# A change to a kernel

A Trainium2 kernel in raw Bass. Each change is traced through the code before it is run; then its result is given, and at the end why.

## The inputs

From the reference program:

~~~python
kernel_name = 'mk_xattn_ffn_d4_seqx_r8_3420c0'
~~~

The reference program's inputs, by name, type and shape:

~~~text
x: float32 [4, 256, 256]
ctx_512: float32 [4, 64, 64]
L0_xattn_Wq: float32 [256, 256]
L0_xattn_Wkv_expand: float32 [512, 64]
L0_xattn_Wout: float32 [256, 256]
L0_ffn_wg: float32 [256, 8]
L0_ffn_W: float32 [8, 256, 256]
L0_ffn_b: float32 [8, 256]
L1_xattn_Wq: float32 [2048, 256]
L1_xattn_w_kc_q: float32 [16, 128, 192]
L1_xattn_w_kc_kv: float32 [16, 128, 64]
L1_xattn_W_qr: float32 [16, 192, 64]
L1_xattn_W_kr: float32 [16, 64, 64]
L1_xattn_Wo: float32 [256, 2048]
L1_ffn_w_gate_up: float32 [2048, 256]
L1_ffn_w_proj: float32 [256, 1024]
L2_xattn_Wq: float32 [2048, 256]
L2_xattn_w_kc_q: float32 [16, 128, 192]
L2_xattn_w_kc_kv: float32 [16, 128, 64]
L2_xattn_W_qr: float32 [16, 192, 64]
L2_xattn_W_kr: float32 [16, 64, 64]
L2_xattn_Wo: float32 [256, 2048]
L2_ffn_router_w: float32 [8, 256]
L2_ffn_gate_up_proj: float32 [8, 256, 1024]
L2_ffn_down_proj: float32 [8, 512, 256]
L2_ffn_shared_gate_w: float32 [256, 512]
L2_ffn_shared_up_w: float32 [256, 512]
L2_ffn_shared_down_w: float32 [512, 256]
L3_xattn_Wq: float32 [2048, 256]
L3_xattn_w_kc_q: float32 [16, 128, 192]
L3_xattn_w_kc_kv: float32 [16, 128, 64]
L3_xattn_W_qr: float32 [16, 192, 64]
L3_xattn_W_kr: float32 [16, 64, 64]
L3_xattn_Wo: float32 [256, 2048]
L3_ffn_gate_w: float32 [64, 256]
L3_ffn_gate_bias: float32 [64]
L3_ffn_w_up_shared: float32 [256, 512]
L3_ffn_w_down_shared: float32 [512, 256]
L3_ffn_w1_experts: float32 [64, 256, 128]
L3_ffn_w2_experts: float32 [64, 128, 256]
~~~

## The kernel

This version passes the check below. Parts that the changes do not touch are left out, as marked.

~~~python
from contextlib import ExitStack
from dataclasses import dataclass
import numpy as np
import concourse.bass as bass
from concourse import mybir
ALU = mybir.AluOpType
ACT = mybir.ActivationFunctionType
F32 = mybir.dt.float32
BF16 = mybir.dt.bfloat16
AX_X = mybir.AxisListType.X
P = 128
NB, SEQ, D = 4, 256, 256
TOK = NB * SEQ
# ... lines 14 to 16 left out
HP = NH // 2
# ... lines 18 to 31 left out
class Semaphores:
# ... lines 33 to 37 left out
    def retire(self):
        old, self.used, self.ctx = Retired(self.used, self.ctx), [], ExitStack()
        return old
# ... lines 41 to 602 left out
        self.G, self.val, self.chosen, self.at, self.top, self.slot = G, val, chosen, at, top, slot
# ... lines 604 to 678 left out
def latent(nc, L, a, G, u, B, ps, S, PV, xn, XT, val, old=None, banks_free=None, add_row=None, early=None, tri16=None, ones16=None, const=None):
# ... lines 680 to 698 left out
    before = G.pair_loads
# ... lines 700 to 720 left out
    def sync(sp):
# ... lines 722 to 724 left out
        if old is not None:
            old.clear(sp)
# ... lines 727 to 731 left out
    def tensor(pe):
# ... lines 733 to 844 left out
        def attend(t):
# ... lines 846 to 849 left out
            for j in range(HP):
                mm = nc.tensor.matmul(o_ps[:, 0:D], pT[:, t % 2, j, :], PV[:, t // 2, j, :], start=j == 0, stop=j == HP - 1)
# ... lines 852 to 859 left out
        def rate(t):
            pe.wait_ge(XT_ready, t + 1)
            E_ = val.shape[2]
            for c in range(KC):
                mm = nc.tensor.matmul(x_ps[:, 0:E_], XT[:, c, t * P:(t + 1) * P], G.router[L][:, c, :], start=c == 0, stop=c == KC - 1)
# ... lines 865 to 921 left out
    def scalar(act):
# ... lines 923 to 959 left out
        for t in range(NT + 1):
# ... lines 961 to 973 left out
            if live(t - 1):
                act.wait_ge(n_turned, t)
                nc.scalar.copy(XT[:, :, (t - 1) * P:t * P], turned(x_ps)).then_inc(XT_ready, 1)
# ... lines 977 to 1006 left out
    def vector(dve):
# ... lines 1008 to 1039 left out
        def keep_folded(j):
            dve.wait_ge(pv_made, j + 1)
            nc.vector.tensor_copy(PV[:, :, j, :].rearrange("p (m r) o -> p r m o", r=2),
# ... lines 1043 to 1111 left out
def latent_layer(nc, L, a, G, S, PV, xn, XT, val, old):
    with Mem(nc, f"lat{L}") as u:
# ... lines 1114 to 1117 left out
        own = latent(nc, L, a, G, u, B, ps, S, PV, xn, XT, val, old)
# ... lines 1119 to 1124 left out
def attend_and_feed(nc, G, SC, PV, XT, qw, ready):
    FC, STEPS, HALF = 8, 16, NT // 2
    FIRST = 7
    SLOTS = NT + 4
    wg = qw[:, 0:8].rearrange("p c (k g f) -> p c k g f", k=KC, g=2)
    wd = qw[:, 8:12].rearrange("p c x -> p (c x)").rearrange("p (c o) -> p c o", o=D)
    with Mem(nc, "af1") as u:
        mx = u.sb("mx", [P, NT, NH])
        pT = u.sb("pT", [P, 2, HP, P])
        x1 = u.sb("x1", [P, 2, D])
        small = u.sb("small", [P, NT, 9])
        sg = u.sb("sg", [P, BANK])
        hid = u.sb("hid", [P, 2, BANK])
        sq = u.sb("sq", [P, 2, BANK])
        squares = u.sb("squares", [P, 2, BANK])
        ones = u.sb("ones", [P, 1])
        inv = u.sb("inv", [P, NT])
        ps = u.ps("ps", [P, 8, BANK])
        p_ps = ps[:, 0:2].rearrange("p b (j x) -> p (b j) x", x=P)
        a_ps, x_ps, g_ps = ps[:, 2], ps[:, 3], ps[:, 4:6]
        o_ps = [ps[:, 6:8].rearrange("p b (t o) -> p (b t) o", o=D), ps[:, 0:2].rearrange("p b (t o) -> p (b t) o", o=D)]
        rms_ps = x_ps[:, D:D + NT]
        names = ("shifted", "exped", "totalled", "probs", "p_turned", "pT_ready", "attended", "added", "stat", "inverted", "normed",
                 "x_turned", "XT_ready")
        (shifted, exped, totalled, probs, p_turned, pT_ready, attended, added, stat, inverted, normed, x_turned, XT_ready) = (
            u.sem(n) for n in names)
        names = ("made", "silued", "gated", "squared", "sqd", "folded", "cleared", "rms_made", "rms_scaled", "rms_raised", "fed")
        made, silued, gated, squared, sqd, folded, cleared, rms_made, rms_scaled, rms_raised, fed = (u.sem(n) for n in names)
        def live(t):
            return 0 <= t < NT
        def fresh(t):
            return ready <= t < NT
        def step_of(j):
            return j - FIRST
        def wide(v):
            return v.unsqueeze(2).to_broadcast([P, NH, HL])
        with nc.Block() as block:
            @block.tensor
            def _(pe):
                def turn_p(t):
                    need(pe, probs, t + 1 - ready)
                    need(pe, pT_ready, t)
                    for j in range(HP):
                        mm = nc.tensor.transpose(p_ps[:, j, :], SC[:, t, 2 * j:2 * j + 2, :].rearrange("p h l -> p (h l)"), G.ident[:])
                    mm.then_inc(p_turned, 1)
                def attend(t):
                    pe.wait_ge(pT_ready, t + 1)
                    need(pe, added, t)
                    for j in range(HP):
                        mm = nc.tensor.matmul(a_ps[:, 0:D], pT[:, t % 2, j, :], PV[:, t // 2, j, :], start=j == 0, stop=j == HP - 1)
                    mm.then_inc(attended, 1)
                def turn_x(t):
                    pe.wait_ge(normed, t + 1)
                    need(pe, XT_ready, t)
                    for c in range(KC):
                        mm = nc.tensor.transpose(x_ps[:, c * P:(c + 1) * P], x1[:, t % 2, c * P:(c + 1) * P], G.ident[:])
                    mm.then_inc(x_turned, 1)
                def make(s):
                    c, h = s % FC, s // FC
                    if c == 0:
                        pe.wait_ge(XT_ready, HALF * (h + 1))
                    need(pe, gated, s)
                    for g in range(2):
                        for k in range(KC):
                            mm = nc.tensor.matmul(g_ps[:, g, :], wg[:, c, k, g, :], XT[:, k, h * BANK:(h + 1) * BANK], start=k == 0, stop=k == KC - 1)
                    mm.then_inc(made, 1)
                def fold(s):
                    c, h = s % FC, s // FC
                    pe.wait_ge(gated, s + 1)
                    if s == FC:
                        pe.wait_ge(pT_ready, NT)
                    for t in range(HALF):
                        mm = nc.tensor.matmul(o_ps[h][:, t, :], hid[:, s % 2, t * P:(t + 1) * P], wd[:, c, :],
                                              start=c == 0 and t % 2 == 0, stop=c == FC - 1, skip_group_check=True)
                    mm.then_inc(folded, 1)
                def sum_squares(h):
                    pe.wait_ge(sqd, FC * (h + 1))
                    pe.wait_ge(cleared, 1)
                    pe.wait_ge(XT_ready, NT)
                    for t in range(HALF):
                        mm = nc.tensor.matmul(rms_ps[:, HALF * h + t:HALF * h + t + 1], squares[:, h, t * P:(t + 1) * P], ones[:], start=True, stop=True)
                    mm.then_inc(rms_made, 1)
                def feed(s):
                    if s < STEPS:
                        make(s)
                    if 0 < s <= STEPS:
                        fold(s - 1)
                    if s == FC + 1:
                        sum_squares(0)
                for j in range(2, SLOTS):
                    if live(j - 2):
                        turn_p(j - 2)
                    if live(j - 4):
                        turn_x(j - 4)
                    if live(j - 2):
                        attend(j - 2)
                    if step_of(j) >= 0:
                        feed(step_of(j))
                for s in range(step_of(SLOTS), STEPS + 1):
                    feed(s)
                sum_squares(1)
            @block.scalar
            def _(act):
                def silu(s):
                    act.wait_ge(made, s + 1)
                    need(act, gated, s)
                    nc.scalar.activation(sg[:], g_ps[:, 0, :], ACT.Silu).then_inc(silued, 1)
                def square(s):
                    act.wait_ge(gated, s + 1)
                    need(act, sqd, s - 1)
                    nc.scalar.activation(sq[:, s % 2, :], hid[:, s % 2, :], ACT.Square).then_inc(squared, 1)
                for j in range(2, SLOTS):
                    if live(j - 2):
                        t = j - 2
                        act.wait_ge(p_turned, t + 1)
                        need(act, attended, t - 1)
                        nc.scalar.copy(pT[:, t % 2], p_ps).then_inc(pT_ready, 1)
                    if fresh(j):
                        act.wait_ge(shifted, j + 1 - ready)
                        nc.scalar.activation(SC[:, j], SC[:, j], ACT.Exp).then_inc(exped, 1)
                    if live(j - 4):
                        t = j - 4
                        act.wait_ge(x_turned, t + 1)
                        nc.scalar.copy(XT[:, :, t * P:(t + 1) * P], x_ps[:, 0:D].rearrange("p (c x) -> p c x", c=KC)).then_inc(XT_ready, 1)
                    if step_of(j) >= 0:
                        silu(step_of(j))
                        square(step_of(j))
                for s in range(step_of(SLOTS), STEPS):
                    silu(s)
                    square(s)
            @block.gpsimd
            def _(pool):
                link = Chain(pool)
                def raise_half(h):
                    pool.wait_ge(rms_scaled, h + 1)
                    part = inv[:, HALF * h:HALF * (h + 1)]
                    nc.gpsimd.tensor_tensor(part, part, G.power[:, 0:1].to_broadcast([P, HALF]), ALU.pow).then_inc(rms_raised, 1)
                for j in range(2, SLOTS):
                    if fresh(j - 1):
                        t = j - 1
                        pool.wait_ge(totalled, t + 1 - ready)
                        nc.gpsimd.tensor_tensor(SC[:, t], SC[:, t], wide(mx[:, t, :]), ALU.mult).then_inc(probs, 1)
                    if live(j - 3):
                        t = j - 3
                        pool.wait_ge(stat, t + 1)
                        inverse_std(nc, link, small[:, t, :], G.power).then_inc(inverted, 1)
                raise_half(0)
                raise_half(1)
            @block.vector
            def _(dve):
                link = Chain(dve)
                def gate(s):
                    dve.wait_ge(silued, s + 1)
                    need(dve, folded, s - 1)
                    need(dve, squared, s - 1)
                    nc.vector.tensor_tensor(hid[:, s % 2, :], sg[:], g_ps[:, 1, :], ALU.mult).then_inc(gated, 1)
                def add_square(s):
                    h = s // FC
                    dve.wait_ge(squared, s + 1)
                    if s % FC == 0:
                        nc.vector.tensor_copy(squares[:, h, :], sq[:, s % 2, :]).then_inc(sqd, 1)
                    else:
                        dve.wait_ge(sqd, s)
                        nc.vector.tensor_tensor(squares[:, h, :], squares[:, h, :], sq[:, s % 2, :], ALU.add).then_inc(sqd, 1)
                def scale_half(h):
                    dve.wait_ge(rms_made, h + 1)
                    part = slice(HALF * h, HALF * (h + 1))
                    nc.vector.tensor_scalar(inv[:, part], rms_ps[:, part], 1.0 / 1024, float(np.finfo(np.float32).eps), ALU.mult, ALU.add).then_inc(rms_scaled, 1)
                def add_half(h):
                    dve.wait_ge(rms_raised, h + 1)
                    dve.wait_ge(folded, FC * (h + 1))
                    for t in range(HALF * h, HALF * (h + 1)):
                        nc.vector.scalar_tensor_tensor(out=G.X[:, t, :], in0=o_ps[h][:, t % HALF, :], scalar=inv[:, t:t + 1], in1=G.X[:, t, :],
                                                       op0=ALU.mult, op1=ALU.add).then_inc(fed, 1)
                def feed(s):
                    if s < STEPS:
                        gate(s)
                    if 0 < s <= STEPS:
                        add_square(s - 1)
                    if s == FC + 2:
                        scale_half(0)
                    if s == FC + 3:
                        add_half(0)
                nc.vector.memset(ones[:], 1.0).then_inc(cleared, 1)
                for j in range(2, SLOTS):
                    if fresh(j):
                        shift(nc, dve, SC, mx, j).then_inc(shifted, 1)
                    if live(j - 4):
                        t = j - 4
                        dve.wait_ge(inverted, t + 1)
                        need(dve, x_turned, t - 1)
                        normalise(nc, G.X[:, t, :], x1[:, t % 2, :], small[:, t, :]).then_inc(normed, 1)
                    if fresh(j - 1):
                        dve.wait_ge(exped, j - ready)
                        sums(nc, dve, SC, mx, j - 1).then_inc(totalled, 1)
                    if live(j - 3):
                        t = j - 3
                        dve.wait_ge(attended, t + 1)
                        nc.vector.tensor_tensor(G.X[:, t, :], G.X[:, t, :], a_ps[:, 0:D], ALU.add).then_inc(added, 1)
                        dve.wait_ge(added, t + 1)
                        norm_stats(nc, link, G.X[:, t, :], small[:, t, :]).then_inc(stat, 1)
                    if step_of(j) >= 0:
                        feed(step_of(j))
                for s in range(step_of(SLOTS), STEPS + 1):
                    feed(s)
                scale_half(1)
                add_half(1)
                dve.wait_ge(fed, NT)
def shift(nc, dve, SC, mx, t):
    nc.vector.tensor_reduce(mx[:, t, :], SC[:, t], AX_X, ALU.max)
    dve.drain()
    return nc.vector.tensor_tensor(SC[:, t], SC[:, t], mx[:, t, :].unsqueeze(2).to_broadcast([P, NH, HL]), ALU.subtract)
def sums(nc, dve, SC, mx, t):
    nc.vector.tensor_reduce(mx[:, t, :], SC[:, t], AX_X, ALU.add)
    dve.drain()
    return nc.vector.reciprocal(mx[:, t, :], mx[:, t, :])
class FirstFold:
    def __init__(self, m, G):
        flat = G.pairs[:].rearrange("p a x -> p (a x)")
        self.wa, self.wkr = flat[:, 0:CW[-1]], flat[:, CW[-1]:CW[-1] + 2 * P]
        self.PV = m.sb("PV", [P, NB, HP, D])
        self.M = m.sb("M", [P, 2, KC, 2, 4 * 96])
        self.krT = m.sb("krT", [P, 3, NB * HL])
        self.Nw = m.sb("Nw", [P, 2, D])
        self.W2 = [m.sb("W2", [P, 3, 2, NB, 2, HL])]
        self.tab = m.sb("tab", [P, 3, 4, SEQ])
CW = [0, 1024, 1792, 2048, 3072, 3840]
def fold_piece(nc, G, F, aux, i, wa, wkr):
    wq = wa[:, CW[0]:CW[1]].rearrange("k (h i) -> k h i", h=4)
    kcq = wa[:, CW[1]:CW[2]].rearrange("k (h q) -> k h q", h=4)
    kv = wa[:, CW[2]:CW[3]].rearrange("k (h d) -> k h d", h=4)
    wo = wa[:, CW[3]:CW[4]].rearrange("k (h o) -> k h o", h=4)
    qr = wa[:, CW[4]:CW[5]].rearrange("r (c u x) -> r c u x", c=3, u=2)
    def keys(c):
        p0 = wkr[c].start_partition()
        return nc.tensor.matmul(aux[:, 0, c % 2 * 256:(c % 2 + 1) * 256], wkr[c], G.kT[p0:p0 + DC, :], start=True, stop=True)
    if i < 4:
        for ic in range(KC):
            mm = nc.tensor.matmul(aux[:, 0, ic * 192:(ic + 1) * 192], wq[:, i, ic * P:(ic + 1) * P], kcq[:, i], start=True, stop=True)
    elif i == 4:
        keys(0)
        mm = keys(1)
    elif i == 5:
        keys(2)
        for h in range(4):
            half = 64 * (h % 2)
            mm = nc.tensor.matmul(aux[half:half + 64, 1, (h // 2) * D:(h // 2 + 1) * D], kv[:, h], wo[:, h], start=True, stop=True)
    elif i < 9:
        c = i - 6
        for x in range(2):
            for e in range(2):
                mm = nc.tensor.matmul(aux[:, e, x * 256:(x + 1) * 256], qr[64 * e:64 * e + 64, c, x], F.krT[64 * e:64 * e + 64, c, :],
                                      start=True, stop=True)
    else:
        for m in range(NB // 2):
            for odd in range(2):
                for h in range(2):
                    b, to = 2 * m + odd, h ^ odd
                    mm = nc.tensor.matmul(aux[64 * to:64 * to + 64, odd, m * D:(m + 1) * D], G.kT[DC * h:DC * (h + 1), b * HL:(b + 1) * HL],
                                          F.Nw[DC * h:DC * (h + 1), i - 9], start=True, stop=True)
    return mm
def keep_folded_piece(nc, F, aux, g, i):
    if i < 4:
        return nc.scalar.copy(F.M[:, g % 2, :, :, i * 96:(i + 1) * 96], aux[:, 0, 0:384].rearrange("p (k u x) -> p k u x", k=KC, u=2))
    if i == 4:
        return nc.scalar.copy(F.krT[:, 0:2, :], aux[:, 0, :].rearrange("p (c l) -> p c l", c=2))
    if i == 5:
        nc.scalar.copy(F.krT[:, 2, :], aux[:, 0, 0:256])
# ... lines 1393 to 1405 left out
    return nc.scalar.copy(F.PV[:, :, 2 * g + i - 9, :].rearrange("p (m r) o -> p r m o", r=2), aux[:].rearrange("p r (m o) -> p r m o", m=2))
def roped_scores(nc, a, G, XT, SC, F, qw, begun, old):
    GROUPS, STEPS, PIECES, CHUNKS = 4, 6, 11, 12
    SLOTS = ((None, 0, 1), (2, 3, 4), (None, 5, 6), (7, 8, None), (None, 9, 10), (None, None, None))
    WHEN = [3 * (k // 2) + k % 2 for k in range(CHUNKS)]
    def pieces_before(n):
        return sum(p is not None for m in range(min(n, STEPS * (GROUPS - 1))) for p in SLOTS[m % STEPS])
    def chunks_begun(n):
        return sum(m <= n for m in WHEN)
    with Mem(nc, "fold1") as u:
# ... lines 1416 to 1439 left out
        names = ("w_loaded", "ones_set", "ready", "summed", "scaled", "marked", "quantised", "widened")
        w_loaded, ones_set, ready, summed, scaled, marked, quantised, widened = (u.sem(n) for n in names)
        with nc.Block() as block:
            @block.sync
            def _(sp):
                for g in range(1, GROUPS):
# ... lines 1446 to 1455 left out
                    if g == 1:
                        old.clear(sp)
# ... lines 1458 to 1460 left out
            def _(pe):
                def total(k):
# ... lines 1463 to 1467 left out
                    pe.wait_ge(ready, k + 1)
# ... lines 1469 to 1481 left out
                def project(g, st, x):
# ... lines 1483 to 1486 left out
                    for ic in range(KC):
                        mm = nc.tensor.matmul(q_ps[:, n % 2, x, :], F.M[:, g % 2, ic, x, c * P:(c + 1) * P],
                                              XT[:, ic, half * BANK:(half + 1) * BANK], start=ic == 0, stop=ic == KC - 1)
# ... lines 1490 to 1504 left out
                for g in range(GROUPS):
                    for st in range(STEPS):
                        n = g * STEPS + st
                        before, between, after = SLOTS[st] if g + 1 < GROUPS else (None, None, None)
# ... lines 1509 to 1522 left out
            def _(act):
                def start(k):
# ... lines 1525 to 1528 left out
                    link(nc.scalar.copy(wbf[:, k % 2, :], qw[:, k, :]))
                    if k:
                        act.wait_ge(summed, k)
                    nc.scalar.activation(ab[:], wbf[:, k % 2, :], ACT.Abs).then_inc(ready, 1)
                def widen(k):
                    act.wait_ge(quantised, k + 1)
                    nc.scalar.copy(qw[:, k, :], res[:]).then_inc(widened, 1)
# ... lines 1536 to 1538 left out
                def keep_scores(n):
                    g, half = n // 2, n % 2
                    act.wait_ge(scored, 3 * n + 3)
                    nc.scalar.copy(SC[:, 4 * half:4 * half + 4, 4 * g:4 * g + 4, :].rearrange("p t h l -> p t (h l)"), s_ps[:]).then_inc(sc_kept, 1)
                def exp(t):
                    act.wait_ge(shifted, t + 1)
                    nc.scalar.activation(SC[:, t], SC[:, t], ACT.Exp).then_inc(exped, 1)
                link = Chain(act)
                act.dma_start(qw[:, 0, :], a["L1_gu"][0, 0].rearrange("p k g f -> p (k g f)")).then_inc(first_loaded, 16)
                act.dma_start(qw[:, 1:8].rearrange("p c x -> p (c x)").rearrange("p (c x) -> p c x", c=7),
                              a["L1_gu"].rearrange("e c p k g f -> (e c) p (k g f)")[1:8].rearrange("c p x -> p c x")).then_inc(w_loaded, 16)
                act.dma_start(qw[:, 8:12].rearrange("p c x -> p (c x)").rearrange("p (e c x) -> p e c x", e=2, c=4),
# ... lines 1551 to 1553 left out
                for g in range(GROUPS):
                    for st in range(STEPS):
                        n = g * STEPS + st
                        before, between, after = SLOTS[st] if g + 1 < GROUPS else (None, None, None)
# ... lines 1558 to 1580 left out
            def _(dve):
# ... lines 1582 to 1585 left out
                for n in range(GROUPS * STEPS):
# ... lines 1587 to 1615 left out
                    if n == GROUPS * STEPS - 3:
                        dve.wait_ge(sc_kept, 2 * GROUPS - 1)
                        shift(nc, dve, SC, mx, 0).then_inc(shifted, 1)
                    if n == GROUPS * STEPS - 2:
                        dve.wait_ge(exped, 1)
                        sums(nc, dve, SC, mx, 0).then_inc(totalled, 1)
                for t in range(1, begun):
                    shift(nc, dve, SC, mx, t).then_inc(shifted, 1)
                for t in range(1, begun):
                    dve.wait_ge(exped, t + 1)
                    sums(nc, dve, SC, mx, t).then_inc(totalled, 1)
            @block.gpsimd
            def _(pool):
# ... lines 1629 to 1637 left out
                for t in range(begun):
                    pool.wait_ge(totalled, t + 1)
                    nc.gpsimd.tensor_tensor(SC[:, t], SC[:, t], mx[:, t, :].unsqueeze(2).to_broadcast([P, NH, HL]), ALU.mult).then_inc(probs, 1)
# ... lines 1641 to 1643 left out
def routed_layer(nc, L, a, G, E, K, NTL, XT, xn, val, wa, wb, w_loaded, sw1, sw2, s_loaded, out=None, old=None, up1=None, val_next=None, early=None):
# ... lines 1645 to 1648 left out
    F = 4 * P if GLU else P
# ... lines 1650 to 1661 left out
    with Mem(nc, f"moe{L}") as u:
# ... lines 1663 to 1710 left out
        if GLU:
# ... lines 1712 to 1714 left out
            wb_second = XT[:].rearrange("p c (w x o) -> p (c w) x o", w=1, o=D)
        else:
            wa_second = XT[:, 0, :].rearrange("p (w c f) -> p w c f", c=KC, f=F)
            wb_second = XT[:, 1, :].rearrange("p (w c o) -> p w c o", c=FC, o=D)
# ... lines 1719 to 1778 left out
        if GLU:
# ... lines 1780 to 1789 left out
            then = latent(nc, L + 1, a, G, u, B, ps, w[:, 0:8192].rearrange("p (c b h l) -> p c b h l", c=KC, b=NB, h=NH),
                          wb[:].rearrange("p e c o -> p (e c o)").rearrange("p (b j o) -> p b j o", b=NB, j=HP),
                          xn, XT, val_next, banks_free=banks_free, add_row=add_row,
                          early=early, tri16=tri16, ones16=ones16, const=const)
        with nc.Block() as block:
            @block.sync
            def _(sp):
# ... lines 1797 to 1800 left out
                if GLU:
                    old.clear(sp)
# ... lines 1803 to 1866 left out
            def _(pe):
                def s_make(q):
# ... lines 1869 to 1871 left out
                    if GLU:
                        need(pe, s_up, q)
                        for g in range(2):
                            for k in range(KC):
                                mm = nc.tensor.matmul(s_ps[:, g, :], sw1[c // 2][:, c % 2, k, g, :], XT[:, k, h * BANK:(h + 1) * BANK],
                                                      start=k == 0, stop=k == KC - 1)
                    else:
                        need(pe, s_half, q - 1)
                        for k in range(KC):
                            mm = nc.tensor.matmul(s_ps[:, q % 2, :], sw1[:, c, k, :], XT[:, k, h * BANK:(h + 1) * BANK],
# ... lines 1882 to 2254 left out
def sorted_layer(nc, a, G, early, XT, xn, val, sw1, sw2, out):
    E, K, NTL, FIXED = 64, TOP, 80, 32
    SUB, H, F = P // 2, 2, P
# ... lines 2258 to 2261 left out
    with Mem(nc, "f3") as u:
# ... lines 2263 to 2289 left out
        wa_second = XT[:, 0, :].rearrange("p (w c f) -> p w c f", c=KC, f=F)
        wb_second = XT[:, 1, :].rearrange("p (w c o) -> p w c o", c=1, o=D)
# ... lines 2292 to 2301 left out
        stored, before = G.loaded, list(G.x_loads)
# ... lines 2303 to 2320 left out
        with nc.Block() as block:
# ... lines 2322 to 2365 left out
            def _(pe):
                def s_make(q):
# ... lines 2368 to 2371 left out
                    for k in range(KC):
                        mm = nc.tensor.matmul(s_ps[:, q % 2, :], sw1[:, c, k, :], XT[:, k, h * BANK:(h + 1) * BANK], start=k == 0, stop=k == KC - 1)
# ... lines 2374 to 2552 left out
                def keep_y(n):
                    need(dve, stored[n % YR], 16 * (before[n % YR] + n // YR))
                    dve.wait_ge(folded, n + 1)
                    nc.vector.tensor_copy(y[:, n % YR, :], y_ps[:, n % 2, 0:D]).then_inc(y_kept, 1)
                second_b = {}
                def keep_wb(n):
                    if n == FIXED:
                        weights_landed(dve)
                        dve.wait_ge(rows_ready, 1)
                        dve.wait_ge(s_made, SQ)
                    if n % 4 == 0:
                        load_rows(expert_row, mybir.EngineType.DVE, 1, n, second_b, E - 1)
                    need(dve, folded, n - WR + 1)
                    nc.vector.tensor_copy(wb_second[:, n % WR].rearrange("p c o -> p (c o)"),
                                          wb[:, bass.ds(second_b[n], 1)].rearrange("p e c o -> p (e c o)")).then_inc(wb_kept, 1)
                for i in range(PAIRS + 2):
                    for n in pair(i - 1):
                        need(dve, h_turned, n - 1)
                        dve.wait_ge(made, n + 1)
                        nc.vector.tensor_scalar(r[:, n % 2, :], h_ps[:, n % 2, 0:F], 0.0, None, ALU.max).then_inc(acted, 1)
                    for n in pair(i - 1):
                        if n >= FIXED:
                            keep_wb(n)
                    for n in pair(i - 2):
                        keep_y(n)
                    if i % 2 == 0 and i // 2 < 4 + 3 * K:
                        weigh(i // 2)
                for k in range(PAIRS // 2 + 1, 4 + 3 * K):
                    weigh(k)
                for t in range(NT):
                    dve.wait_ge(got[t], got_before[t] + 16)
                    for k in range(K):
                        c = t * K + k
                        if c:
                            dve.wait_ge(added, c)
                        nc.vector.scalar_tensor_tensor(out=G.X[:, t, :], in0=planes[:, t, k, :], scalar=weight[:, c:c + 1], in1=G.X[:, t, :],
                                                       op0=ALU.mult, op1=ALU.add).then_inc(added, 1)
                dve.wait_ge(added, NT * K)
def program(nc, a, out):
    sems = Mem.sems = Semaphores(nc)
    G = Mem(nc, "g")
    with G:
        G.ident = G.sb("ident", [P, P])
        G.power = G.sb("power", [P, 2])
        G.X = G.sb("X", [P, NT, D])
        G.ctxT = G.sb("ctxT", [DC, NB * HL])
        G.kT = G.sb("kT", [P, NB * HL])
        G.tri = G.sb("tri", [P, P])
        G.iota = G.sb("iota", [P, 1])
        G.count = G.sb("count", [P, P], BF16)
        G.count32 = G.sb("count32", [P, P])
        G.router = {L: G.sb(f"router{L}", [P, KC, E]) for L, E in ((0, 8), (2, 8), (3, 64))}
        G.bias = G.sb("bias", [P, 64])
        G.loaded = [G.ctx.enter_context(nc.semaphore(f"x_loaded{s}")) for s in range(8)]
        G.got = [G.ctx.enter_context(nc.semaphore(f"row_got{s}")) for s in range(8)]
        G.x_loads, G.row_loads = [0] * 8, [0] * 8
        G.pairs = G.sb("pairs", [P, 2, 2048])
        G.pair_loaded = [G.ctx.enter_context(nc.semaphore(f"pair_loaded{s}")) for s in range(2)]
        G.pair_loads = 0
        def load_pairs(L):
            for p in range(2):
                nc.sync.dma_start(G.pairs[:, p, 0:1536], a[f"L{L}_wa"][p]).then_inc(G.pair_loaded[p], 16)
                nc.sync.dma_start(G.pairs[DC * p:DC * (p + 1), p, 1536:2048], a[f"L{L}_wb"][p]).then_inc(G.pair_loaded[p], 16)
        G.sorted = nc.dram_tensor("sorted", (SORTED, WIDE), F32, kind="Internal").ap()
        G.filled = [G.ctx.enter_context(nc.semaphore(f"filled{s}")) for s in range(2)]
        G.sent = [G.ctx.enter_context(nc.semaphore(f"sent{s}")) for s in range(2)]
        G.s_loaded = {L: G.ctx.enter_context(nc.semaphore(f"s_loaded{L}")) for L in (2, 3)}
        def load_routed(L, m, wa_shape, wb_shape):
            wa = m.sb("wa", wa_shape)
            wb = m.sb("wb", wb_shape)
            w_loaded = m.sem("w_loaded")
            nc.scalar.dma_start(wa[:].rearrange("p e c f -> p (e c f)"), a[f"L{L}_wa2"]).then_inc(w_loaded, 16)
            nc.scalar.dma_start(wb[:].rearrange("p e c o -> p (e c o)"), a[f"L{L}_wb2"]).then_inc(w_loaded, 16)
            return wa, wb, w_loaded
        with Mem(nc, "L1q") as w:
            XT = w.sb("XT", [P, KC, TOK])
            G.zero = w.sb("zero", [P, WIDE])
            F = FirstFold(w, G)
            layer0(nc, a, G, XT, F)
            old = sems.retire()
# ... lines 2633 to 2642 stand in the diff
            sw2 = w.sb("sw2", [P, 4, D])
            XT = w.sb("XT", [P, KC, TOK])
            xn = w.sb("xn", [P, NT, D])
            val = w.sb("val", [P, NT, 64])
            early = Early(G, val, w.sb("chosen", [P, NT, 64], BF16), w.sb("at", [P, NT, 64]), w.sb("top", [P, NT, 8]),
                          w.sb("slot", [P, NT, 8], mybir.dt.int32))
            with Mem(nc, "L2w") as v:
                val2 = v.sb("val", [P, NT, 8])
                sw1 = (up1[:].rearrange("p f c x -> p (f c x)").rearrange("p (f c g x) -> p f c g x", f=2, c=KC, g=2),
                       v.sb("sw1", [P, 2, KC, 2, P])[:])
                for h in range(2):
                    nc.scalar.dma_start(sw1[h], a["L2_sw1"][:, 2 * h:2 * h + 2]).then_inc(G.s_loaded[2], 16)
                nc.scalar.dma_start(sw2[:], a["L2_sw2"]).then_inc(G.s_loaded[2], 16)
                with Mem(nc, "L2a") as m:
                    S = m.sb("S", [P, KC, NB, NH, HL])
                    PV = m.sb("PV", [P, NB, HP, D])
                    latent_layer(nc, 2, a, G, S, PV, xn, XT, val2, old)
                old.release()
                old = sems.retire()
                load_pairs(3)
                with Mem(nc, "f2") as m:
                    wa, wb, w_loaded = load_routed(2, m, [P, 8, KC, 1024], [P, 8, 4, D])
                    routed_layer(nc, 2, a, G, 8, 1, 12, XT, xn, val2, wa, wb, w_loaded, sw1, sw2, G.s_loaded[2], old=old, up1=up1, val_next=val, early=early)
                old.release()
            sorted_layer(nc, a, G, early, XT, xn, val, up1, sw2, out)
def rope_tables(length, dim):
    inv = (1.0 / 10000.0 ** (np.arange(0, dim, 2, dtype=np.float32) / np.float32(dim))).astype(np.float32)
    f = np.arange(length, dtype=np.float32)[:, None] * inv[None, :]
    return np.repeat(np.sin(f), 2, axis=-1).astype(np.float32), np.repeat(np.cos(f), 2, axis=-1).astype(np.float32)
def lay_out(inp):
    a = {"x": inp["x"].reshape(TOK, D), "ctx_512": inp["ctx_512"].reshape(NB * HL, DC)}
    a["c_ident"] = np.eye(P, dtype=np.float32)
    sin, cos = rope_tables(HL, DC)
    sign = np.concatenate([-np.ones(DC // 2), np.ones(DC // 2)]).astype(np.float32)
    a["c_rope_k"] = np.stack([np.concatenate([cos, cos]), np.concatenate([sin * sign, sin * sign])])
    a["c_head_mask"] = (np.arange(P)[:, None] // 16 == np.arange(8)[None]).astype(np.float32)
    a["c_causal"] = np.where(np.arange(HL)[None] <= np.arange(P)[:, None], 0.0, -1e30).astype(np.float32)
    a["L0_wkvT"] = inp["L0_xattn_Wkv_expand"].T
    a["L0_wqT"] = inp["L0_xattn_Wq"].T
    a["L0_woutT"] = inp["L0_xattn_Wout"].T
    a["L0_ffn_wg"] = inp["L0_ffn_wg"]
    a["L0_w"] = inp["L0_ffn_W"].reshape(8, D, KC, P).transpose(3, 2, 0, 1).reshape(P, -1)
    a["L0_b"] = np.concatenate([inp["L0_ffn_b"], np.zeros((P - 8, D), np.float32)])
    a["c_tri"] = np.triu(np.ones((P, P), np.float32), 1)
    a["c_count"] = np.tile(np.arange(P, dtype=np.float32)[None], (P, 1))
    a["c_iota"] = np.arange(P, dtype=np.float32)[:, None]
    def pair(x, rows):
        r, h, c = x.shape
        return x.reshape(r, HP, 2, c).transpose(1, 0, 2, 3).reshape(HP, rows, 2 * c)
    for L in (1, 2, 3):
        w = {k: inp[f"L{L}_xattn_{k}"] for k in ("Wq", "w_kc_q", "w_kc_kv", "W_qr", "W_kr", "Wo")}
        wq = pair(w["Wq"].reshape(NH, P, D).transpose(1, 0, 2), P)
        kcq = w["w_kc_q"].transpose(2, 0, 1)
        qr = w["W_qr"].transpose(1, 0, 2)
        kv = pair(w["w_kc_kv"].transpose(1, 0, 2), P)
        wo = pair(w["Wo"].reshape(D, NH, P).transpose(2, 1, 0), P)
        kr = pair(w["W_kr"].transpose(1, 0, 2), DC)
        if L == 1:
            def four(x):
                return x.reshape(4, 4, *x.shape[1:])
            wq1 = four(w["Wq"].reshape(NH, P, D)).transpose(0, 2, 1, 3).reshape(4, P, -1)
            kcq1 = four(w["w_kc_q"]).transpose(0, 2, 1, 3).reshape(4, P, -1)
            kv1 = four(w["w_kc_kv"]).transpose(0, 2, 1, 3).reshape(4, P, -1)
            wo1 = four(w["Wo"].reshape(D, NH, P).transpose(1, 2, 0)).transpose(0, 2, 1, 3).reshape(4, P, -1)
            qr1 = np.zeros((4, 2, DC, 3, 2, P), np.float32)
            for g in range(4):
                for c in range(3):
                    for e in range(2):
                        h = c + e
                        lo, hi = max(96 * h, P * c), min(96 * h + 96, P * c + P)
                        for half in range(2):
                            qr1[g, e, :, c, half, lo - P * c:hi - P * c] = w["W_qr"][4 * g + h, 96 * half + lo - 96 * h:96 * half + hi - 96 * h].T
            a["L1_wa"] = np.concatenate([wq1, kcq1, kv1, wo1, qr1.reshape(4, P, -1)], axis=2)
            kr1 = four(w["W_kr"])
            a["L1_wb"] = np.concatenate([kr1[:, h] for h in (0, 1, 1, 2, 2, 3)], axis=2)
            continue
        a[f"L{L}_wa"] = np.concatenate([wq, pair(kcq[:P], P), pair(qr[:P], P), kv, wo], axis=2)
        a[f"L{L}_wb"] = np.concatenate([pair(kcq[P:], DC), pair(qr[P:], DC), kr], axis=2)
    sin, cos = (x.T for x in rope_tables(SEQ, 192))
    packed = np.arange(4 * 96).reshape(3, P) % 96
# ... lines 2723 to 2756 left out
~~~

## The check

Each version is built for the chip and then run in the instruction-level simulator with its race detector on. The run must end, and the outputs must be finite and agree with the reference within bounds. A version can fail by a data race, a semaphore race, a deadlock, NaN or inf, wrong values, a read of memory that it has not written, or a refusal by the build. The simulator fills memory that was never written with NaN and refuses most reads of bytes that still belong to an earlier tile. The race detector takes semaphore waits and drains, with what follows from them, as order. Queue order serves between TensorE's matmuls and transposes, except in the row-tile case below; on another engine it does not order a compute instruction's write after an earlier compute instruction's read, whatever the distance. It also counts as data races, when nothing orders them, two engines on one PSUM bank and 32-partition quadrant, reads included; two matmuls from different row tiles of one tiling mode into one bank and quadrant; and two Pool instructions in which different Q7 cores both read or both write the same 16 partitions, the cores being counted from each operand's start partition. A wait on an engine's compute instruction covers its earlier compute instructions. Most reads of SBUF or PSUM bytes last written under another tensor's name are refused, padding included.

## Change 1, to the kernel above

~~~diff
--- before.py
+++ after.py
@@ -2633,10 +2633,10 @@
             qw = w.sb("qw", [P, 12, BANK])
             with Mem(nc, "L1a") as m:
                 SC = m.sb("SC", [P, NT, NH, HL])
-                roped_scores(nc, a, G, XT, SC, F, qw, 2, old)
+                roped_scores(nc, a, G, XT, SC, F, qw, 1, old)
                 old.release()
                 load_pairs(2)
-                attend_and_feed(nc, G, SC, F.PV, XT, qw, 2)
+                attend_and_feed(nc, G, SC, F.PV, XT, qw, 1)
         old = sems.retire()
         with Mem(nc, "L23w") as w:
             up1 = w.sb("sw1", [P, 4, KC, P])
~~~

### Trace

1. The diff has two hunks' worth of edits in `program`.
   - `roped_scores(..., qw, 2, old)` becomes `1`. This is `begun`, which bounds the softmax tiles handled in block "fold1": `SC[:, t]`, `mx`, `shifted`, `exped`, `totalled`, `probs`.
   - `attend_and_feed(..., XT, qw, 2)` becomes `1`. This is `ready`, which enters `fresh(t)` and the thresholds on `shifted`, `exped`, `totalled`, `probs`. No shape, bank or allocation moves in the printed lines.

2. `begun` = 1 in `roped_scores`, vector side. At n = 21, `dve.wait_ge(sc_kept, 7)` then `shift(..., 0)` gives shifted 1. At n = 22, `dve.wait_ge(exped, 1)` then `sums(..., 0)` gives totalled 1. Both `for t in range(1, begun)` loops are now empty. Pool's `for t in range(begun)` runs t = 0 only: it waits totalled >= 1 and multiplies `SC[:, 0]`. The vector and Pool counts agree.

3. Does ScalarE in "fold1" still call `exp(1)`? Its `exp(t)` waits `shifted >= t + 1`, and the call sites lie in the left-out lines 1558 to 1580. A fixed call with t = 1 would hang there, while one bounded by `begun` would be fine. The printed lines do not settle it.

4. After "fold1", tile 0 holds finished probabilities, while tiles 1 to 7 hold raw scores. The second block must therefore shift, exponentiate, total and scale tiles 1 to 7.

5. `ready` = 1 in `attend_and_feed`: `fresh(t)` is 1 <= t < 8. Every engine loop is `for j in range(2, SLOTS)` with SLOTS = 12.
   - DVE `if fresh(j): shift(..., j)` covers j = 2..7, six shifts. Tile 1 has none, because j never equals 1.
   - ScalarE `if fresh(j)` covers j = 2..7, six exps, tile 1 absent.
   - DVE `if fresh(j - 1)` covers tiles 1..7, seven totals.
   - Pool `if fresh(j - 1)` covers tiles 1..7, seven products.

6. Do the thresholds tolerate that? On ScalarE, `act.wait_ge(shifted, j + 1 - ready)` at j = 2 asks for shifted >= 2. On DVE at j = 2, the memset comes first, then `shift(nc, dve, SC, mx, 2).then_inc(shifted, 1)` takes shifted to 1. Next `live(-2)` is false and `fresh(1)` is true, so `dve.wait_ge(exped, j - ready)` asks for exped >= 1.

7. Who can raise `exped` to 1? Only ScalarE's Exp, which sits behind its wait for shifted >= 2. Who can raise `shifted` to 2? Only DVE's shift at j = 3, which sits behind its wait for exped >= 1. Nothing else in this block increments either semaphore, so the two engines wait on each other. With `ready` = 2 the same trip asked for shifted >= 1, and `fresh(1)` was false, so it passed.

8. The other engines at that point:
   - TensorE j = 2: `need(pe, probs, 0)` asks for nothing beyond zero, so tile 0 is transposed and p_turned is 1. ScalarE copies `pT`, pT_ready is 1, and tile 0 is attended.
   - TensorE j = 3: `need(pe, probs, 1)`. Pool at j = 2 waits `totalled >= 1`, which stands behind DVE's blocked wait, so TensorE stops too.

9. Does a race or bad read come before the stop? The accesses made include DVE on `SC[:, 2]` and `mx[:, 2]`, with a `drain` between the reduce and the subtract; TensorE reads of `SC[:, 0]`; and the usual `p_ps`, `pT`, `a_ps` chain ordered by `p_turned` and `pT_ready`. Tile 2 and tile 0 are disjoint slices of `SC`. `SC[:, 2]` was written by `keep_scores` in the earlier block under the same name. No unordered pair appears.

10. `load_pairs(2)` issues DMAs on sync before the block and touches only `G.pairs`; neither argument reaches it. For the build, slices of t stay within 0..7.

11. Weighing: the cycle in steps 6 and 7 depends only on per-engine program order and counts, so it holds on every schedule. Tile 1's missing shift and Exp would give wrong probabilities, but no output can be reached past the cycle. If the unseen ScalarE lines in "fold1" have a fixed `exp(1)`, the stop comes earlier and is of the same kind. The forecast is that ScalarE waits for shifted >= 2 and DVE for exped >= 1 at j = 2, and the run never ends.

Verdict before the run: it deadlocks (chance of passing: 2 in 100).

### Result

The version deadlocked.

~~~text
DeadlockException: Deadlock detected!
simulate(): machine quiescent with 12 timeline(s) still parked — deadlock:
  Core 0: ACT waits for DVE, DVE waits for ACT.
  Core 0: ACT is stuck at I-3596 (Activation, kernel.py:1244): af1_shifted (Sem209) is 1 and must be >= 2. DVE I-3800 (TensorTensor, kernel.py:1336) would add 1, but comes 5 instructions after I-3795, where DVE is stuck; 4 more instructions would add to it.
  Core 0: DVE is stuck at I-3795 (TensorReduce, kernel.py:1338): af1_exped (Sem210) is 0 and must be >= 1. ACT I-3596 (Activation, kernel.py:1244) would add 1, but ACT is stuck at it; 5 more instructions would add to it.
  Core 0: PE is stuck at I-3245 (EventSemaphore, just before kernel.py:1168): af1_probs (Sem212) is 0 and must be >= 1. PL I-3739 (TensorTensor, kernel.py:1266) would add 1, but PL is stuck at i
~~~

## Trying a fix

Steps 5 to 7 found it: ACT at I-3596 needs `af1_shifted` >= 2 and has 1; DVE at I-3795 needs `af1_exped` >= 1 and has 0. Both loops must begin at tile 1, supplying its missing shift and Exp; lowering thresholds would leave tile 1 wrong.

~~~diff
--- before.py
+++ after.py
@@ -1234,5 +1234,5 @@
                     need(act, sqd, s - 1)
                     nc.scalar.activation(sq[:, s % 2, :], hid[:, s % 2, :], ACT.Square).then_inc(squared, 1)
-                for j in range(2, SLOTS):
+                for j in range(min(ready, 2), SLOTS):
                     if live(j - 2):
                         t = j - 2
@@ -1307,5 +1307,5 @@
                         add_half(0)
                 nc.vector.memset(ones[:], 1.0).then_inc(cleared, 1)
-                for j in range(2, SLOTS):
+                for j in range(min(ready, 2), SLOTS):
                     if fresh(j):
                         shift(nc, dve, SC, mx, j).then_inc(shifted, 1)
~~~

Trip j = 1 adds only `shift` and Exp on tile 1; every other guard there is false. ScalarE's wait for shifted >= j then matches the shifts of tiles 1 to j, and DVE's wait for exped >= j - 1 matches Exp of tile j - 1. Pool already covers tiles 1 to 7. No space or bank changes. The remaining risk is a fault that the early stop hid, which looks small. Chance of passing: 93 in 100.

The patched version passed the check.

The run confirms that trip j = 1 in the scalar and vector loops cures the fault; it was not run on a chip. The change stays whole, and no line with a wait is added; trip j = 1 only runs ScalarE's existing wait on `shifted` once more. "Both loops must begin at tile 1" is too strong: a shift and an Exp placed before the loops would supply the same. Pool's `range(2, SLOTS)` is right for `ready` = 1, but would miss tile 0's product at `ready` = 0.

## Why change 1 failed

The deciding rule is the code's own count of increments: a loop over j, or code before it, must handle the first tile for which its guard, `fresh`, holds, or the thresholds counted from `ready` run ahead of the increments. Before the change the loops' 2 equalled `ready`, which protected these lines.

A chip would hang too: the Trainium skill's page on debugging hangs names unsatisfiable semaphore waits as a cause (not run).

The trace in hindsight. The forecast was right. Steps 5 to 7 decided it, and their counts hold: six shifts and six Exps, matching the message's one done, one named and 4 more for `shifted`, and one named and 5 more for `exped`. Step 8's stop of TensorE at `probs` 1 is also in the message.

One small falsehood, in step 1: "two hunks' worth of edits"; the diff has one hunk with two changed calls.

Step 3 rested on left-out lines. The stall in `af1` settles its doubt: "fold1" had finished, so no `exp(1)` hung there. Step 8's reading of `need(pe, probs, 0)` relied on an unprinted helper and fits the message.

To carry over. When a parameter moves the first item that a pipelined block must process, check that each producer's loop reaches that item or that code before the loop handles it, and recount the first trip's wait thresholds against the increments made before it.
